# A change to a kernel

A Trainium2 kernel in Tile. Each change is traced through the code before it is run; then its result is given, and at the end why.

## The inputs

From the reference program:

~~~python
kernel_name = 'mk_decoder_postln_d4_seqx_r8_d5ea24'
~~~

The reference program's inputs, by name, type and shape:

~~~text
x: float32 [32, 64, 128]
ctx_1024: float32 [32, 64, 128]
mask_1x1xSxS2_bk0: bool [1, 1, 64, 64]
mask_Bx1x1xS2_ik0: int32 [32, 1, 1, 64]
mask_1x1xSxS2_ik0: int32 [1, 1, 64, 64]
L0_attn_wq: float32 [128, 128]
L0_attn_bq: float32 [128]
L0_attn_wk: float32 [128, 128]
L0_attn_bk: float32 [128]
L0_attn_wv: float32 [128, 128]
L0_attn_bv: float32 [128]
L0_attn_wo: float32 [128, 128]
L0_attn_bo: float32 [128]
L0_xattn_Wq_c: float32 [128, 128]
L0_xattn_bq_c: float32 [128]
L0_xattn_Wk_s: float32 [128, 128]
L0_xattn_bk_s: float32 [128]
L0_xattn_Wv_s: float32 [128, 128]
L0_xattn_bv_s: float32 [128]
L0_xattn_Wq_s: float32 [128, 128]
L0_xattn_bq_s: float32 [128]
L0_xattn_Wk_c: float32 [128, 128]
L0_xattn_bk_c: float32 [128]
L0_xattn_Wv_c: float32 [128, 128]
L0_xattn_bv_c: float32 [128]
L0_xattn_Wg: float32 [128, 256]
L0_xattn_bg: float32 [128]
L0_ffn_wqkv: float32 [2, 128, 1536]
L0_ffn_q_scale: float32 [2, 64]
L0_ffn_k_scale: float32 [2, 64]
L0_ffn_wo: float32 [2, 512, 128]
L0_ffn_ln_g: float32 [2, 128]
L0_ffn_ln_b: float32 [2, 128]
L0_ffn_w1: float32 [2, 128, 682]
L0_ffn_b1: float32 [2, 682]
L0_ffn_w2: float32 [2, 341, 128]
L0_ffn_b2: float32 [2, 128]
L1_attn_wq: float32 [1024, 128]
L1_attn_w_kv_down: float32 [64, 128]
L1_attn_w_k_up: float32 [1024, 64]
L1_attn_w_v_up: float32 [1024, 64]
L1_attn_wo: float32 [128, 1024]
L1_xattn_Wq: float32 [128, 128]
L1_xattn_Wk: float32 [128, 128]
L1_xattn_Wv: float32 [128, 128]
L1_xattn_Wo: float32 [128, 128]
L1_xattn_bo: float32 [128]
L1_ffn_Wr: float32 [8, 128]
L1_ffn_br: float32 [8]
L1_ffn_W1: float32 [8, 512, 128]
L1_ffn_b1: float32 [8, 512]
L1_ffn_W2: float32 [8, 128, 512]
L1_ffn_b2: float32 [8, 128]
L2_attn_Wq: float32 [128, 128]
L2_attn_bq: float32 [128]
L2_attn_Wk: float32 [128, 128]
L2_attn_bk: float32 [128]
L2_attn_Wv: float32 [128, 128]
L2_attn_bv: float32 [128]
L2_attn_Wo: float32 [128, 128]
L2_attn_bo: float32 [128]
L2_xattn_Wq: float32 [128, 128]
L2_xattn_bq: float32 [128]
L2_xattn_Wk: float32 [128, 128]
L2_xattn_bk: float32 [128]
L2_xattn_Wv: float32 [128, 128]
L2_xattn_bv: float32 [128]
L2_xattn_Wo: float32 [128, 128]
L2_xattn_bo: float32 [128]
L2_ffn_gate_w: float32 [128, 8]
L2_ffn_gate_b: float32 [8]
L2_ffn_w1: float32 [8, 128, 512]
L2_ffn_b1: float32 [8, 512]
L2_ffn_w2: float32 [8, 512, 128]
L2_ffn_b2: float32 [8, 128]
L3_attn_Wq: float32 [128, 128]
L3_attn_bq: float32 [128]
L3_attn_Wk: float32 [128, 128]
L3_attn_bk: float32 [128]
L3_attn_Wv: float32 [128, 128]
L3_attn_bv: float32 [128]
L3_attn_Wo: float32 [128, 128]
L3_attn_bo: float32 [128]
L3_attn_token_positions: int32 [256]
L3_xattn_Wq: float32 [128, 128]
L3_xattn_bq: float32 [128]
L3_xattn_Wk: float32 [128, 128]
L3_xattn_bk: float32 [128]
L3_xattn_Wv: float32 [128, 128]
L3_xattn_bv: float32 [128]
L3_ffn_kernel: bfloat16 [128, 128]
L3_ffn_input_scale: float32 [1]
L3_ffn_kernel_scale: float32 [1]
L3_ffn_bias: bfloat16 [128]
~~~

## The kernel

This version passes the check below. Parts that the changes do not touch are left out, as marked.

~~~python
import math
from contextlib import ExitStack
import ml_dtypes
import numpy as np
import concourse.bass as bass
import concourse.tile as tile
from concourse import mybir
from concourse._compat import with_exitstack
F32 = mybir.dt.float32
BF16 = mybir.dt.bfloat16
I32 = mybir.dt.int32
U8 = mybir.dt.uint8
U32 = mybir.dt.uint32
AF = mybir.ActivationFunctionType
ALU = mybir.AluOpType
AX = mybir.AxisListType
P = 128
B, S, D = 32, 64, 128
NT = B * S
NBLK = 4
TB = NT // NBLK
BPB = B // NBLK
TPB = TB // P
# ... lines 24 to 32 stand in the diff
MASKED = -float(2.0**66)
EPS = 1e-5
def _constants():
# ... lines 36 to 39 left out
    c["ident2"] = (p[:, None] % 64 == p[None, :] % 64).astype(f)
    q, k = p % 64, np.arange(64)
    c["causal"] = np.where(k[None, :] <= q[:, None], f(0), f(MASKED)).astype(f)
    c["head4"] = ((p[:, None] % 32) // 8 == np.arange(4)[None, :]).astype(f)
# ... lines 44 to 52 stand in the diff
        (f(2.0) * np.arange(4, dtype=f) / f(8) * f(math.log(10000.0))).astype(f)
    )
    th3 = pos[:, None] * (f(1.0) / f(10000.0) ** (np.arange(0, 8, 2, dtype=f) / f(8)))
    for name, th in (("r0", th0), ("r3", th3)):
        th = th.astype(f)[:, (p % 8) // 2].T
        cos, sin = np.cos(th), np.sin(th) * sgn8
        s8 = f(1.0 / math.sqrt(8))
# ... lines 60 to 68 left out
    half = np.arange(0, 64, 2, dtype=f)
    base = (half + f(0.4 * 64)) / f(1.4 * 64)
# ... lines 71 to 90 left out
        self.rows, self.n, self.at, self.pieces = rows, 0, {}, []
# ... lines 92 to 94 left out
        self.at[name] = (self.n, a.shape[1], a.shape[0])
# ... lines 96 to 102 left out
def _packs(i):
# ... lines 104 to 106 left out
    def pack(name, **pieces):
        packs[name] = pk = _Pack(P)
        for n, a in pieces.items():
# ... lines 110 to 116 stand in the diff
    def attn8(name, pre, names, rope=False, bias=True, out=True):
        wq, wk, wv, wo = (np.asarray(i[pre + n]) for n in names[:3] + (names[3] if out else names[2],))
        pc = dict(wq=wq.T, wk=wk.T, wv=wv.T)
# ... lines 120 to 166 left out
    row = lambda v: np.asarray(v).reshape(1, -1)
# ... lines 168 to 183 left out
    at = {n: pk.at for n, pk in packs.items()}
# ... lines 185 to 210 left out
def bc(ap, axis, n):
    ap = ap.unsqueeze(axis)
    shape = list(ap.shape)
    shape[axis] = n
    return ap.to_broadcast(shape)
# ... lines 216 to 218 left out
    def at(self, step, place, f):
        self.work.setdefault((step, place), []).append(f)
# ... lines 221 to 224 left out
class Decoder:
    def __init__(self, ctx, tc, ins, at, out):
        self.tc, self.nc, self.ins, self.at, self.out = tc, tc.nc, ins, at, out
        pool = lambda name, **k: ctx.enter_context(tc.tile_pool(name=name, bufs=1, **k))
        self.keep, self.work = pool("keep"), None
# ... lines 230 to 236 stand in the diff
        n = 1024 if tag == "S" else 512
        return self.psum.tile([P, n], F32, tag=tag, name=name, bufs=self.BUFS8[tag])
    def sb(self, shape, tag, bufs, dt=F32):
        return self.work.tile(shape, dt, tag=tag, name=tag, bufs=bufs)
    def q2(self, shape, name, dt=F32):
        return self.work.tile(shape, dt, tag="q2", name=name, bufs=self.NQ[0])
    def q4(self, shape, name, dt=F32):
        return self.work.tile(shape, dt, tag="q4", name=name, bufs=self.NQ[1])
    def const(self, shape, name, dt=F32, bufs=1):
        return self.keep.tile(shape, dt, tag=name, name=name, bufs=bufs)
    def once(self, shape, name, dt=F32):
        return self.sb(shape, name, 1, dt)
    def load(self, tile_, src):
        self.nc.sync.dma_start(tile_, src)
    ROTATING = dict(
# ... lines 252 to 254 left out
    def load_pack(self, name):
        n = self.ins[name].shape[1]
        tag, bufs = self.ROTATING.get(name, ("w_" + name, 1))
        t = self.keep.tile([P, n], F32, tag=tag, name="w_" + name, bufs=bufs)
        src = self.ins[name]
        if src.shape[0] == 1:
            src = src[0].partition_broadcast(P)
        self.load(t[:, :n], src)
        return {k: t[:r if r > 1 else P, o : o + w] for k, (o, w, r) in self.at[name].items()}
    def mm(self, out, lhsT, rhs, start=True, stop=True):
        self.nc.tensor.matmul(out, lhsT=lhsT, rhs=rhs, start=start, stop=stop)
    def tt(self, out, a, b, op, eng=None):
        (eng or self.nc.vector).tensor_tensor(out=out, in0=a, in1=b, op=op)
# ... lines 268 to 280 stand in the diff
            if b == 0:
                self.rows = self.load_pack("rows")
# ... lines 283 to 292 left out
        self.alibi = self.const([P, 2048], "alibi", BF16)
# ... lines 294 to 297 left out
        self.ident = self.c["ident"]
        self.ident2 = self.const([P, P], "ident2", BF16)
        nc.vector.tensor_copy(self.ident2, self.c["ident2"])
        self.identb = self.const([P, P], "identb", BF16)
        nc.vector.tensor_copy(self.identb, self.c["ident"])
        self.causal = self.const([P, 64], "causal", BF16)
# ... lines 304 to 315 stand in the diff
        for n in range(2):
            v = self.const([P, BPB, 8, 2, 9], f"v8_{n}")
            nc.gpsimd.memset(v, 0.0)
# ... lines 319 to 334 stand in the diff
        nc.gpsimd.tensor_scalar(r[:, :n], var, EPS, None, ALU.add)
        self.tt(r[:, :n], r[:, :n], self.nhalf[:, :n], ALU.pow, nc.gpsimd)
        return r
    def layernorm(self, z, last=False):
        nc = self.nc
        st = self.sb([P, TPB, 6], "bnst", 3)
# ... lines 341 to 353 left out
    def transposed(self, x):
        ps = self.ps("M", "xTps")
        for t in range(TPB):
            self.nc.tensor.transpose(ps[:, t * P : (t + 1) * P], x[:, t, :], self.ident)
        xT = self.const([P, TB], "xT", bufs=6)
        self.nc.scalar.copy(xT, ps)
        return xT
    def residual(self, x, row):
# ... lines 362 to 368 stand in the diff
        for t in range(TPB):
# ... lines 370 to 376 stand in the diff
                eng.tensor_scalar(
                    x[:, t, :], z[:, t, :], mv[:, t, 0:1], r[:, t : t + 1], ALU.subtract, ALU.mult
                )
        else:
            nb = self.sb([P, TPB], "nb", 3)
# ... lines 382 to 388 stand in the diff
            self.nc.tensor.transpose(ps[:, t * P : (t + 1) * P], self.xt[blk][:, t, :], self.ident)
        xT = self.const([P, TB], "xT", bufs=6)
        self.nc.scalar.copy(xT, ps)
        self.xT[blk] = xT
# ... lines 393 to 445 left out
        ps = self.ps8("S", "s8")
# ... lines 447 to 476 left out
    def attn8_turn(self, pr):
        flat = pr.rearrange("p h k -> p (h k)")
        out = []
        for h in range(2):
            ps = self.ps8("G", "ptps").rearrange("p (n q) -> p n q", q=P)
            for j in range(4):
                c = (4 * h + j) * P
                self.nc.tensor.transpose(ps[:, j, :], flat[:, c : c + P], self.ident)
            o = self.q2([P, 4, P], "pT")
# ... lines 486 to 492 stand in the diff
        def start():
            w = setup["w"] = self.w[name]
            setup["row"] = row
            if has_out and "bv" in w:
                ps = self.ps8("G", "bvps")
                self.mm(ps[:, 0:D], w["bv"].to_broadcast([P, P]), w["wo"])
                setup["row"] = self.sb([P, D], "borow", 2)
                self.tt(setup["row"], ps[:, 0:D], row, ALU.add)
            if rope is None and "bq" in w:
# ... lines 502 to 508 stand in the diff
            m, gg = divmod(n, 2)
            blk, pp = divmod(m, 2)
            prs[n] = self.attn8_scores(blk, pp, gg, prep[blk][0], mask)
        def turn(n):
            pTs[n] = self.attn8_turn(prs.pop(n))
        def values(n):
# ... lines 515 to 540 left out
        def turn_a(m):
            ps = self.ps8("G", "aT")
            a = os_.pop(m)
            for i in range(2):
                nc.tensor.transpose(ps[:, i * P : (i + 1) * P], a[:, i, :], self.ident)
            aT = self.sb([P, 2, P], "aT", 2)
            nc.scalar.copy(aT, ps[:, 0:256].rearrange("p (n q) -> p n q", q=P))
            os_[m] = aT
        def out(m):
# ... lines 550 to 554 left out
            if has_out:
                ps = self.ps8("G", "y8")
                aT = os_.pop(m)
                for j in range(2):
                    self.mm(ps[:, j * D : (j + 1) * D], aT[:, j, :], setup["w"]["wo"])
                self.tt(z, ps[:, 0:256].rearrange("p (t d) -> p t d", d=D), x, ALU.add)
# ... lines 561 to 584 stand in the diff
        st, cols = [{} for _ in range(NBLK)], {}
        def start():
            w = self.w[name]
            for n, b, f in (("hbg", "bg", 0.5), ("bqc", "bqc", s), ("bqs", "bqs", s)):
                cols[n] = self.once([P, 1], "c_" + n)
                nc.vector.tensor_scalar(cols[n], w[b], f, None, ALU.mult)
        def project(blk):
            w = self.w[name]
            xT, cT = self.xT[blk], self.ctxT[blk]
# ... lines 594 to 601 left out
        def values(blk):
            w = self.w[name]
            xT, cT = self.xT[blk], self.ctxT[blk]
# ... lines 605 to 612 left out
        def score(blk):
# ... lines 614 to 664 left out
        for blk in range(NBLK):
# ... lines 666 to 688 left out
        ps = self.ps8("S", "s64")
# ... lines 690 to 740 left out
        st = {}
        ys = {}
        def start(i):
            st[i] = project(i)
# ... lines 745 to 750 left out
        def score(i):
            (q, k), v = st[i]
            st[i] = (self.scores64(q, k, nh), v)
# ... lines 754 to 758 left out
        def values(i):
            pTs, v = st[i]
            st[i] = self.values64(pTs, v)
        def out(i):
            oT = st.pop(i)
            if i % 2 == 0:
                ys[i // 2] = self.ps8("G", "y64")
            y = ys[i // 2][:, (i % 2) * D : (i % 2 + 1) * D]
            w = wo(i)
            for m in range(nh):
                self.mm(y, oT[m // 4][:, m % 4, :], w[:, m * D : (m + 1) * D], m == 0, m == nh - 1)
            if i % 2:
                done(i, ys.pop(i // 2)[:, 0:256].rearrange("p (t d) -> p t d", d=D))
# ... lines 772 to 779 left out
        cur, tabs = {}, []
        def tables():
            for l in range(2):
                t = self.once([P, 256], f"xtab{l}")
                self.tt(t, self.c["xpos"], self.rows[f"qk{l}"], ALU.mult)
                tabs.append(t.rearrange("p (c s d) -> p c s d", c=2, d=64))
# ... lines 786 to 829 left out
        def turn(t1):
            qk = []
            for c in range(2):
                d = self.q2([P, 4, P], f"qk{c}")
                self.turned64(t1[:, 8 * c : 8 * c + 8, :], d)
                qk.append([d])
            return qk
# ... lines 837 to 907 left out
    def latent_attn(self, sp, base, name):
        nc = self.nc
        tab = self.c["r1"].rearrange("p (c s d) -> p c s d", c=2, d=64)
        lats, zs = {}, {}
# ... lines 912 to 943 left out
        def turn(qk):
            out = []
            for c in range(2):
                d = [self.q2([P, 4, P], f"qk{c}") for _ in range(2)]
                for h in range(2):
                    self.turned64(qk[c][:, 8 * h : 8 * h + 8, :], d[h])
                out.append(d)
            return out
        def done(i, y):
# ... lines 953 to 960 left out
        for blk in range(NBLK):
            sp.at(base + 4 * blk - 1, 7, lambda blk=blk: latent(blk))
            sp.at(base + 4 * blk + 9, 3, lambda blk=blk: self.turn_x(blk))
    def route(self, blk, wr, br, oh, gate=None):
        nc = self.nc
        ps = self.ps8("G", "rps")[:, 0 : TPB * 8].rearrange("p (t e) -> p t e", e=8)
# ... lines 967 to 972 left out
        if gate is not None:
# ... lines 974 to 980 left out
            nc.vector.tensor_reduce(mx, lg, AX.X, ALU.max)
        rank = bc(self.c["rank8"], 1, TPB)
        self.tt(lg, lg, bc(mx, 2, 8), ALU.is_equal)
        self.tt(lg, lg, rank, ALU.mult)
# ... lines 985 to 1066 stand in the diff
            ends = [self.once([P, 8], f"ends{i}") for i in range(2)]
            cur = size
            for i, n in enumerate((1, 2, 4)):
                new = ends[i % 2]
# ... lines 1071 to 1108 stand in the diff
            for c in range(4):
                self.mm(ps[:, c, :], wt[:, c * P : (c + 1) * P], st[j])
            h = self.q2([P, 4, P], "hs")
# ... lines 1112 to 1118 left out
        def second(j):
            h, wt = st.pop(j), wts.pop(j)
            ps = self.ps8("G", "yps")
            for c in range(4):
# ... lines 1123 to 1216 stand in the diff
            for c in range(4):
# ... lines 1218 to 1256 stand in the diff
        for r in range(2):
            self.load(m8[64 * r : 64 * r + 64, :], self.ins["m1"])
        self.mask1 = self.const([P, S], "mask1", BF16)
# ... lines 1260 to 1269 left out
        self.mask3 = self.const([P, B // 2, S], "mask3", BF16)
# ... lines 1271 to 1292 left out
    def to_e4m3fn(self, dst, v, n):
        nc = self.nc
        m = self.q2([P, n], "em")
        nc.vector.tensor_scalar(m.bitcast(I32), v.bitcast(I32), 0x7F800000, None, ALU.bitwise_and)
        nc.vector.tensor_scalar(m, m, 2.0**-6, 1.5 * 2.0**20, ALU.max, ALU.mult)
        self.tt(v, v, m, ALU.add)
# ... lines 1299 to 1305 stand in the diff
        def weights():
            kin = self.once([P, D], "kin", BF16)
            self.load(kin, self.ins["l3f_k"])
# ... lines 1309 to 1315 left out
        def rounded(blk):
            xb = self.q2([P, TB], "xb", BF16)
            nc.scalar.copy(xb, self.xT[blk])
            q = xq[blk] = self.q2([P, TB], "xq", BF16)
            self.to_e4m3fn(q, self.quotient(xb, k["in"], TB), TB)
        def product(blk):
# ... lines 1322 to 1327 left out
            self.tt(yb, yb, bc(k["bias"], 1, TPB), ALU.add)
            z = self.q2([P, TPB, D], "z")
# ... lines 1330 to 1341 stand in the diff
    k.setup()
    rows = k.rows
    x, c = (lambda b: k.xT[b]), (lambda b: k.ctxT[b])
    s8 = 1.0 / math.sqrt(8)
# ... lines 1346 to 1353 stand in the diff
    k.local_transformer(sp, n, ("l0f0", "l0f1"))
    late(sp, n + 9, "l0f1")
# ... lines 1356 to 1388 stand in the diff
        tc.manual_schedule(engines={mybir.EngineType.PE}),
    ):
        sp.run()
def kernel(**inputs):
    import concourse.bacc as bacc
    from concourse.bass_utils import run_bass_kernel_spmd
    arrays, at = _host(inputs)
    nc = bacc.Bacc("TRN2", target_bir_lowering=False, num_devices=1)
    ins = {
# ... lines 1398 to 1405 left out
~~~

## The check

Each version is built for the chip and then run in the instruction-level simulator with its race detector on. The run must end, and the outputs must be finite and agree with the reference within bounds. A version can fail by a data race, a semaphore race, a deadlock, NaN or inf, wrong values, a read of memory that it has not written, or a refusal by the build. The simulator fills memory that was never written with NaN and refuses most reads of bytes that still belong to an earlier tile. Tile gives a tile its slot at its first write; tiles of one tag take their slots in the order in which the code first writes them, while other ready work may be reordered; a deadlock over slots is found when the kernel is built.

## Change 1, to the kernel above

~~~diff
--- before.py
+++ after.py
@@ -24,9 +24,9 @@
 CAP = 80
 NEXP = 8
 NTT = NT // P
-HT = NTT // 2
-HTL = HT + NEXP - 1
-SLOTS = HTL * P
+NTL = NTT + NEXP - 1
+XR = D + 4
+SORTED = NEXP * NT + NEXP * P - P
 EROW = 2 * 4 * P + 4 + P
 HID = 341
 HCH = ((0, 128), (128, 128), (256, 85))
@@ -44,9 +44,12 @@
     c["shift"] = ((p[:, None] + 1 == p[None, :]) & (p[None, :] % 64 != 0)).astype(f)
     c["tri"] = (p[:, None] <= p[None, :]).astype(f)
     c["rank8"] = np.broadcast_to(f(8) - np.arange(8, dtype=f), (P, 8))
-    c["ebase"] = np.broadcast_to(np.arange(8, dtype=f) * f(CAP), (P, 8))
-    c["first"] = np.broadcast_to(np.arange(HTL, dtype=f) * f(P), (P, HTL))
-    c["row"] = p[:, None].astype(f)
+    e = np.arange(8, dtype=f)
+    c["base1"] = np.broadcast_to((e * f(NT) - f(1)) / f(P), (P, 8))
+    c["base2"] = np.broadcast_to((e * f(CAP) - f(1)) / f(P), (P, 8))
+    c["last2"] = np.broadcast_to(e * f(CAP) + f(CAP - 1), (P, 8))
+    c["first"] = np.broadcast_to(np.arange(NTL, dtype=f) * f(P), (P, NTL))
+    c["token"] = (np.arange(NTT)[None, :] * P + p[:, None]).astype(f)
     pos = np.arange(S, dtype=f)
     sgn8 = np.where(p % 2 == 0, f(-1), f(1))[:, None]
     th0 = pos[:, None] / np.exp(
@@ -110,7 +113,7 @@
             pk.add(n, a)
     cst = _constants()
     first = ("ident", "ident2", "causal", "head4", "r0")
-    late = ("first", "row", "ebase", "rank8", "tri")
+    late = ("first", "base1", "base2", "last2", "token", "rank8", "tri")
     pack("const0", **{n: cst[n] for n in first})
     pack("const1", **{n: v for n, v in cst.items() if n not in first + late})
     pack("const2", **{n: cst[n] for n in late})
@@ -230,7 +233,7 @@
         self.psum = None
     BUFS = dict(S=2, PT=2, O=1, Y=1, M=2)
     BUFS8 = dict(S=2, G=4)
-    NQ = (27, 10)
+    NQ = (26, 10)
     def ps(self, tag, name):
         return self.psum.tile([P, 512], F32, tag=tag, name=name, bufs=self.BUFS[tag])
     def ps8(self, tag, name):
@@ -268,13 +271,13 @@
     def setup(self):
         nc = self.nc
         self.c = self.load_pack("const0")
-        self.xt, self.xT = [], []
+        self.xt, self.xT, self.xfull = [], [], [None] * NBLK
         w = {}
         w["l0a"] = self.load_pack("l0a")
         for b in range(NBLK):
             xT = self.const([P, TB], "xT", bufs=6)
             self.load(xT, self.ins["xT"][:, b * TB : (b + 1) * TB])
-            x = self.const([P, TPB, D], "x", bufs=6)
+            x = self.const([P, TPB, XR], "x", bufs=6)[:, :, 0:D]
             self.load(x, self.ins["x"][:, b * TPB : (b + 1) * TPB, :])
             self.xT.append(xT)
             self.xt.append(x)
@@ -304,12 +307,11 @@
         nc.vector.tensor_copy(self.causal, self.c["causal"])
         self.ones = self.const([P, P], "ones")
         nc.gpsimd.memset(self.ones, 1.0)
-        self.sorted_x, self.sorted_y, self.chosen_x, self.chosen_y = (
-            [self.tc.dram_tile([n, D], F32, name=f"{name}{h}") for h in range(2)]
-            for n, name in (
-                (SLOTS, "sorted_x"), (SLOTS, "sorted_y"), (NEXP * CAP, "chosen_x"), (NEXP * CAP, "chosen_y"),
-            )
-        )
+        self.tokens = self.const([P, NTT], "tokens", I32)
+        nc.vector.tensor_copy(self.tokens, self.c["token"])
+        self.sorted_x = self.tc.dram_tile([SORTED, XR], F32, name="sorted_x")
+        self.chosen_x = self.tc.dram_tile([NEXP * CAP, XR], F32, name="chosen_x")
+        self.token_y = [self.tc.dram_tile([NT, D], F32, name=f"token_y{i}") for i in range(2)]
         self.nhalf = self.const([P, 64], "nhalf")
         nc.gpsimd.memset(self.nhalf, -0.5)
         self.v8 = []
@@ -319,16 +321,22 @@
             nc.gpsimd.memset(v[0:64, :, :, 0, 8:9], 1.0)
             nc.gpsimd.memset(v[64:128, :, :, 1, 8:9], 1.0)
             self.v8.append(v)
-    def clear(self):
+    def clear(self, sp, first):
         self.cleared = []
-        zero = self.q2([P, 4, D], "zero")
-        self.nc.gpsimd.memset(zero, 0.0)
-        for dst in self.sorted_x + self.chosen_x:
-            n = dst.shape[0] // P
-            v = dst.rearrange("(p n) d -> p n d", n=n)
-            for g in range(0, n, 4):
-                m = min(4, n - g)
-                self.cleared.append(self.nc.sync.dma_start(v[:, g : g + m, :], zero[:, 0:m, :]).ins)
+        zero = {}
+        def start():
+            z = zero[0] = self.q2([P, 3, XR], "zero")
+            self.nc.gpsimd.memset(z, 0.0)
+            self.nc.gpsimd.memset(z.bitcast(I32)[:, :, D : D + 1], 1 << 16)
+        def part(dst, o, n, m, d):
+            v = dst[o : o + P * n * m, :].rearrange("(p n m) d -> p n m d", n=n, m=m)
+            i = self.nc.sync.dma_start(v, bc(zero[0][:, 0:m, 0:d], 1, n))
+            self.cleared.append(i.ins)
+        sp.at(first, 7, start)
+        parts = [(self.sorted_x, i * P * 15, 5, 3, XR) for i in range(9)]
+        parts += [(self.chosen_x, 0, 5, 1, XR), (self.token_y[1], 0, 16, 1, D)]
+        for i, p in enumerate(parts):
+            sp.at(first + 1 + 2 * i, 7, lambda p=p: part(*p))
     def rstd(self, var, n):
         nc = self.nc
         r = self.sb([P, TPB], "rstd", 4)
@@ -362,7 +370,7 @@
         r = self.q2([P, TPB, D], "resid")
         self.tt(r, x, bc(row, 1, TPB), ALU.add, self.nc.gpsimd)
         return r
-    def norm(self, blk, z, pool=True):
+    def norm(self, blk, z, pool=True, number=False):
         nc = self.nc
         st = self.sb([P, TPB, 6], "bnst", 3)
         mv = self.sb([P, TPB, 2], "bnmv", 3)
@@ -370,7 +378,10 @@
             nc.vector.bn_stats(st[:, t, :], z[:, t, :])
             nc.vector.bn_aggr(mv[:, t, :], st[:, t, :])
         r = self.rstd(mv[:, :, 1], TPB)
-        x = self.const([P, TPB, D], "x", bufs=6)
+        full = self.const([P, TPB, XR], "x", bufs=6)
+        x = full[:, :, 0:D]
+        if number:
+            nc.gpsimd.tensor_copy(full.bitcast(I32)[:, :, D], self.tokens[:, blk * TPB : (blk + 1) * TPB])
         if pool is None or pool:
             eng = nc.gpsimd if pool else nc.vector
             for t in range(TPB):
@@ -382,7 +393,7 @@
             nc.vector.scalar_tensor_tensor(nb, mv[:, :, 0], -1.0, r[:, 0:TPB], ALU.mult, ALU.mult)
             for t in range(TPB):
                 nc.scalar.activation(x[:, t, :], z[:, t, :], AF.Identity, bias=nb[:, t : t + 1], scale=r[:, t : t + 1])
-        self.xt[blk], self.xT[blk] = x, None
+        self.xt[blk], self.xT[blk], self.xfull[blk] = x, None, full
     def turn_x(self, blk):
         ps = self.ps8("G", "xTps")
         for t in range(TPB):
@@ -486,7 +497,7 @@
             self.nc.scalar.copy(o, ps)
             out.append(o)
         return out
-    def attn8(self, sp, at, name, src=None, rope=None, scale=1.0, row=None, mask=(None, None), has_out=True, prep_at={}):
+    def attn8(self, sp, base, name, src=None, rope=None, scale=1.0, row=None, mask=(None, None), has_out=True, number=False):
         nc = self.nc
         src = src or (lambda b: self.xT[b])
         setup, prep, prs, pTs, os_, zs, rs = {}, {}, {}, {}, {}, {}, {}
@@ -502,7 +513,7 @@
                 setup["bqs"] = self.sb([P, 1], "bqs", 2)
                 nc.vector.tensor_scalar(setup["bqs"], w["bq"], scale, None, ALU.mult)
         def prepare(blk, i):
-            if blk not in prep:
+            if i == 0:
                 prep[blk] = self.attn8_prep(blk, setup["w"], src, rope, scale, setup.get("bqs"))
             prep[blk][1][i]()
         def score(n):
@@ -561,24 +572,20 @@
             else:
                 self.tt(z, os_.pop(m), x, ALU.add, nc.gpsimd)
             if i == 1:
-                self.norm(blk, zs.pop(blk))
-        sp.at(min(at) - 4, 3, start)
-        for blk, first in enumerate(at):
-            steps = prep_at.get(blk, [None] * 3)
+                self.norm(blk, zs.pop(blk), None if number and blk == NBLK - 1 else True, number)
+        sp.at(base - 4, 3, start)
+        for blk in range(NBLK):
             for i in range(3):
-                step, place = steps[i] or (first - 4 + i, 4)
-                sp.at(step, place, lambda blk=blk, i=i: prepare(blk, i))
-            for u in range(4):
-                n = 4 * blk + u
-                sp.at(first + u, 0, lambda n=n: score(n))
-                sp.at(first + u + 2, 2, lambda n=n: turn(n))
-                sp.at(first + u + 2, 5, lambda n=n: values(n))
-            for u in range(2):
-                m = 2 * blk + u
-                if has_out:
-                    sp.at(first + 2 * u + 4, 1, lambda m=m: turn_a(m))
-                sp.at(first + 2 * u + 4, 3, lambda m=m: out(m))
-            sp.at(first + 8, 6, lambda blk=blk: self.turn_x(blk))
+                sp.at(base + 4 * blk - 4 + i, 4, lambda blk=blk, i=i: prepare(blk, i))
+            sp.at(base + 4 * blk + 8, 6, lambda blk=blk: self.turn_x(blk))
+        for n in range(4 * NBLK):
+            sp.at(base + n, 0, lambda n=n: score(n))
+            sp.at(base + n + 2, 2, lambda n=n: turn(n))
+            sp.at(base + n + 2, 5, lambda n=n: values(n))
+        for m in range(2 * NBLK):
+            if has_out:
+                sp.at(base + 2 * m + 4, 1, lambda m=m: turn_a(m))
+            sp.at(base + 2 * m + 4, 3, lambda m=m: out(m))
     def gated_xattn(self, sp, base, name):
         nc = self.nc
         s = 1.0 / math.sqrt(D)
@@ -985,82 +992,89 @@
         rk = self.sb([P, TPB], "rmx", 4)
         nc.vector.tensor_reduce(rk, lg, AX.X, ALU.max)
         self.tt(oh, rank, bc(rk, 2, 8), ALU.is_equal)
-    def expert_slots(self, n):
+    def expert_slot(self, n):
         if not hasattr(self, "slots_w"):
             self.slots_w = [self.keep.tile([P, 3 * EROW], F32, tag="wbig", name=f"wexp{i}", bufs=2) for i in range(2)]
-            self.used_w = 0
-        t = self.slots_w[self.used_w // 3 % 2]
-        o = self.used_w % 3 * EROW
-        self.used_w += 1
+            self.taken_w = self.freed_w = 0
+        assert self.taken_w < self.freed_w + 6
+        t = self.slots_w[self.taken_w // 3 % 2]
+        o = self.taken_w % 3 * EROW
+        self.taken_w += 1
         return t[:, o : o + n]
-    def ranks(self, oh):
-        nc = self.nc
-        ohf = oh.rearrange("p t e -> p (t e)")
+    def free_slot(self):
+        self.freed_w += 1
+    def rank(self, st, blk, base):
+        nc = self.nc
+        t = slice(blk * TPB, (blk + 1) * TPB)
+        oh = st["oh"][:, t, :].rearrange("p t e -> p (t e)")
+        n = TPB * NEXP
         ps = self.ps8("G", "inc")
-        n = HT * NEXP
-        v = lambda a: a.rearrange("p (t e) -> p t e", e=8)
-        self.mm(ps[:, 0:n], self.c["tri"], ohf)
-        self.mm(ps[:, n : 2 * n], self.ones, ohf)
-        inc, tot = v(ps[:, 0:n]), v(ps[:, n : 2 * n])
-        sums = [self.once([P, HT, 8], f"sums{i}") for i in range(2)]
-        tots = self.once([P, HT, 8], "tots")
-        nc.scalar.copy(tots, tot)
-        cur = tots
-        for i, m in enumerate((1, 2, 4)):
-            new = sums[i % 2]
-            nc.gpsimd.tensor_copy(new[:, 0:m, :], cur[:, 0:m, :])
-            self.tt(new[:, m:HT, :], cur[:, m:HT, :], cur[:, 0 : HT - m, :], ALU.add)
-            cur = new
-        pos = self.once([P, HT, 8], "pos")
-        self.tt(pos, inc, tots, ALU.subtract)
-        self.tt(pos, pos, cur, ALU.add)
-        return pos, cur[:, HT - 1, :]
-    def slots(self, pos, oh, first):
-        nc = self.nc
-        self.tt(pos, pos, bc(first, 1, HT), ALU.add)
-        self.tt(pos, pos, oh, ALU.mult)
-        slot = self.once([P, HT], "slot_f")
-        nc.vector.tensor_reduce(slot, pos, AX.X, ALU.add)
-        at = self.sb([P, HT], "slot", 2, U32)
-        nc.vector.tensor_scalar(at, slot, -1.0, None, ALU.add)
-        return at
-    def scatter(self, dst, blks, at, bound=None):
-        done = []
-        for t in range(HT):
-            i = self.nc.gpsimd.indirect_dma_start(
-                dst, bass.IndirectOffsetOnAxis(at[:, t : t + 1], 0), self.xt[blks[t // TPB]][:, t % TPB, :], None,
-                bounds_check=bound, oob_is_err=False,
-            )
-            for d in done:
-                self.tc.declare_no_dep(i.ins, d, reason="rows of different tokens")
-            self.after(i.ins, self.cleared)
-            done.append(i.ins)
-        return done
+        self.mm(ps[:, 0:n], self.c["tri"], oh, True, False)
+        for i in range(1, TPB):
+            self.mm(ps[:, 8 * i : n], self.ones, oh[:, 0 : n - 8 * i], False, False)
+        if blk:
+            self.mm(ps[:, 0:n], self.ones, bc(st["sum"], 1, TPB), False, False)
+        self.mm(ps[:, 0:n], self.ones, bc(base, 1, TPB), False, True)
+        return ps[:, 0:n].rearrange("p (t e) -> p t e", e=8)
+    def tally(self, st, blk):
+        nc = self.nc
+        oh = st["oh"][:, blk * TPB : (blk + 1) * TPB, :].rearrange("p t e -> p e t")
+        new = self.sb([P, 8], "esum", 3)
+        nc.vector.tensor_reduce(new, oh, AX.X, ALU.add)
+        if blk:
+            self.tt(new, new, st["sum"], ALU.add)
+        st["sum"] = new
+    def rows_of(self, st, blk, pos):
+        nc = self.nc
+        oh = st["oh"][:, blk * TPB : (blk + 1) * TPB, :]
+        own = self.sb([P, TPB, 8], "own", 2)
+        self.tt(own, pos, oh, ALU.mult)
+        slot = self.sb([P, TPB], "slot_f", 2)
+        nc.vector.tensor_reduce(slot, own, AX.X, ALU.add)
+        at = st["at", blk] = self.sb([P, TPB], "slot", 3, U32)
+        nc.vector.tensor_copy(at, slot)
+    def scatter(self, dst, src, at, done, behind, bound):
+        i = self.nc.gpsimd.indirect_dma_start(
+            dst, bass.IndirectOffsetOnAxis(at, 0), src, None, bounds_check=bound, oob_is_err=False
+        ).ins
+        for d in done:
+            self.tc.declare_no_dep(i, d, reason="rows of different tokens")
+        self.after(i, behind)
+        done.append(i)
     def after(self, ins, done):
         dep = mybir.DependencyInfo(mybir.DependencyClass.Sync, mybir.DependencyReason.DATA)
         for d in done:
             self.tc.add_manual_dep(ins, d.name, dep, reason="rows of all tokens")
     def load_after(self, tile_, src, done):
         self.after(self.nc.sync.dma_start(tile_, src).ins, done)
-    def gather(self, dst, src, at, t, bound=None):
-        self.nc.gpsimd.indirect_dma_start(
-            dst, None, src, bass.IndirectOffsetOnAxis(at[:, t : t + 1], 0), bounds_check=bound, oob_is_err=False
+    def spread_block(self, st, blk, t, dst, bound):
+        self.scatter(
+            dst, self.xfull[blk][:, t, :], st["at", blk][:, t : t + 1], st["done"], self.cleared, bound
         )
-    def sorted_experts(self, sp, half, name, routed, places, back):
-        nc = self.nc
-        blks = (2 * half, 2 * half + 1)
-        sx, sy = self.sorted_x[half], self.sorted_y[half]
-        k, wts, xg, st, ys = {}, {}, {}, {}, {}
-        def route(i):
-            if i == 0:
-                k["oh"] = self.sb([P, HT, 8], "oh_all", 2)
-            w = self.w[name]
-            self.route(blks[i], w["wr"], self.rows["l1f_br"], k["oh"][:, i * TPB : (i + 1) * TPB, :])
-        def begin():
-            oh = k["oh"]
-            pos, count = self.ranks(oh)
+    def sorted_experts(self, sp, name, ready, tiles, back):
+        nc = self.nc
+        k = dict(done=[], y=[])
+        wts, xg, st, ys, z = {}, {}, {}, {}, {}
+        AHEAD = 6
+        def route(blk):
+            if blk == 0:
+                k["oh"] = self.once([P, NTT, 8], "oh_all")
+            self.route(
+                blk, self.w[name]["wr"], self.rows["l1f_br"], k["oh"][:, blk * TPB : (blk + 1) * TPB, :]
+            )
+        def place(blk):
+            self.rows_of(k, blk, self.rank(k, blk, self.c["base1"]))
+            if blk < NBLK - 1:
+                self.tally(k, blk)
+        def scatter(blk, t):
+            self.spread_block(k, blk, t, self.sorted_x, None)
+        def tables():
+            ps = self.ps8("G", "cnt")
+            self.mm(ps[:, 0:8], self.ones, k["sum"], True, False)
+            for t in range(NTT - TPB, NTT):
+                self.mm(ps[:, 0:8], self.ones, k["oh"][:, t, :], False, t == NTT - 1)
             whole = self.once([P, 8], "whole", I32)
-            nc.vector.tensor_scalar(whole, count, 127.0, None, ALU.add)
+            nc.vector.tensor_scalar(whole, ps[:, 0:8], 127.0, None, ALU.add)
             nc.vector.tensor_scalar(whole, whole, 7, 7, ALU.logical_shift_right, ALU.logical_shift_left)
             size = self.once([P, 8], "size")
             nc.vector.tensor_copy(size, whole)
@@ -1071,38 +1085,39 @@
                 nc.vector.tensor_copy(new[:, 0:n], cur[:, 0:n])
                 self.tt(new[:, n:8], cur[:, n:8], cur[:, 0 : 8 - n], ALU.add)
                 cur = new
-            first = self.once([P, 8], "firsts")
-            self.tt(first, cur, size, ALU.subtract)
-            k["at"] = self.slots(pos, oh, first)
-            done = self.scatter(sx, blks, k["at"])
-            past = self.once([P, HTL, 8], "past")
-            self.tt(past, bc(cur, 1, HTL), bc(self.c["first"], 2, 8), ALU.is_le)
-            ex = self.once([P, HTL], "expert")
+            past = self.once([P, NTL, 8], "past")
+            self.tt(past, bc(cur, 1, NTL), bc(self.c["first"], 2, 8), ALU.is_le)
+            table = k["table"] = self.once([P, 2, NTL], "tiles", I32)
+            ex = self.once([P, NTL], "expert")
             nc.vector.tensor_reduce(ex, past, AX.X, ALU.add)
-            nc.vector.tensor_scalar(ex, ex, float(NEXP - 1), float(P), ALU.min, ALU.mult)
-            k["rows"] = self.sb([P, HTL], "wrows", 2, U32)
-            nc.vector.tensor_scalar(k["rows"], ex, self.c["row"], None, ALU.add)
+            nc.vector.tensor_scalar(table[:, 0, :], ex, float(NEXP - 1), float(P), ALU.min, ALU.mult)
+            jump = self.once([P, 8], "jump")
+            nc.vector.tensor_scalar(jump, size, -1.0, float(NT), ALU.mult, ALU.add)
+            self.tt(past, past, bc(jump, 1, NTL), ALU.mult)
+            nc.vector.tensor_reduce(ex, past, AX.X, ALU.add)
+            self.tt(table[:, 1, :], ex, self.c["first"], ALU.add)
             for j in range(AHEAD):
                 weights(j)
-            for g in range(0, HTL, 4):
-                n = min(4, HTL - g)
-                xg[g // 4] = t = self.q2([P, 4, D], "xsorted")
-                self.load_after(t[:, 0:n, :], sx[g * P : (g + n) * P, :].rearrange("(n p) d -> p n d", p=P), done)
-        AHEAD = 5
+            for j in range(NTL):
+                if j % 3 == 0:
+                    xg[j // 3] = self.q2([P, 3, XR], "xsorted")
+                row = number(1, j, SORTED - P)
+                self.load_after(xg[j // 3][:, j % 3, :], self.sorted_x[bass.ds(row, P), :], k["done"])
+        def number(i, j, most):
+            return nc.values_load(
+                k["table"][0:1, i, j : j + 1], engines=[mybir.EngineType.SP], min_val=0, max_val=most,
+                skip_runtime_bounds_check_because="experts are at most 7 and a tile's rows follow from counts of all tokens",
+            )
         def weights(j):
-            if j < HTL:
-                wts[j] = self.expert_slots(EROW)
-                self.gather(wts[j], self.ins["l1f_w"], k["rows"], j)
-        def turn(g):
-            n = min(4, HTL - 4 * g)
-            t = xg.pop(g)
+            if j < NTL:
+                wts[j] = self.expert_slot(EROW)
+                self.load(wts[j], self.ins["l1f_w"][bass.ds(number(0, j, (NEXP - 1) * P), P), :])
+        def turn(j):
             ps = self.ps8("G", "xsT")
-            for i in range(n):
-                nc.tensor.transpose(ps[:, i * P : (i + 1) * P], t[:, i, :], self.ident)
-            xT = self.q2([P, 4, P], "xsT")
-            nc.scalar.copy(xT[:, 0:n, :], ps[:, 0 : n * P].rearrange("p (n q) -> p n q", q=P))
-            for i in range(n):
-                st[4 * g + i] = xT[:, i, :]
+            nc.tensor.transpose(ps[:, 0:P], xg[j // 3][:, j % 3, 0:D], self.ident)
+            xT = self.sb([P, P], "xsT", 3)
+            nc.scalar.copy(xT, ps[:, 0:P])
+            st[j] = xT
         def hidden(j):
             ps = self.ps8("G", "hps").rearrange("p (c n) -> p c n", n=P)
             wt = wts[j]
@@ -1123,94 +1138,92 @@
                 self.mm(ps[:, 0:D], h[:, c, :], wt[:, (4 + c) * P : (5 + c) * P], c == 0, c == 3)
             if j % 4 == 0:
                 ys[j // 4] = self.q2([P, 4, D], "ysorted")
-            y = ys[j // 4]
-            self.tt(y[:, j % 4, :], ps[:, 0:D], wt[:, 8 * P + 4 :], ALU.add)
-            if j % 4 == 3 or j == HTL - 1:
-                g, n = j // 4 * 4, j % 4 + 1
-                self.load(sy[g * P : (g + n) * P, :].rearrange("(n p) d -> p n d", p=P), y[:, 0:n, :])
+            y = ys[j // 4][:, j % 4, :]
+            self.tt(y, ps[:, 0:D], wt[:, 8 * P + 4 :], ALU.add)
+            at = xg[j // 3].bitcast(U32)[:, j % 3, D : D + 1]
+            self.scatter(self.token_y[0], y, at, k["y"], [], NT - 1)
+            self.free_slot()
             weights(j + AHEAD)
         def tile_(j):
             if j == 0:
                 turn(0)
-            if j % 4 == 2 and j + 2 < HTL:
-                turn(j // 4 + 1)
+                turn(1)
+            if j + 2 < NTL:
+                turn(j + 2)
             hidden(j)
             if j:
                 second(j - 1)
-            if j == HTL - 1:
+            if j == NTL - 1:
                 second(j)
-        def rows_back(i):
-            b = blks[i]
-            z = self.q2([P, TPB, D], "z")
+        def rows_back():
+            for b in range(NBLK):
+                z[b] = self.q2([P, TPB, D], "z")
+                self.load_after(z[b], self.token_rows(0, b), k["y"])
+        def added(b):
+            self.tt(z[b], z[b], self.xt[b], ALU.add)
+            self.norm(b, z.pop(b), False)
+        for b in range(NBLK):
+            sp.at(ready[b], 7, lambda b=b: route(b))
+            sp.at(*((ready[b] + 1, 0.5) if b < NBLK - 1 else (ready[b], 8)), lambda b=b: place(b))
             for t in range(TPB):
-                self.gather(z[:, t, :], sy, k["at"], i * TPB + t)
-            self.tt(z, z, self.xt[b], ALU.add)
-            self.norm(b, z, False)
-        for i in range(2):
-            sp.at(routed[i], 7, lambda i=i: route(i))
-            sp.at(back, 0.3, lambda i=i: rows_back(i))
-            sp.at(back + 1, 6, lambda i=i: self.turn_x(blks[i]))
-        sp.at(routed[1] + 1, 3.2, begin)
-        for j, (step, place) in enumerate(places):
-            sp.at(step, place, lambda j=j: tile_(j))
-    def capacity_experts(self, sp, half, name, routed, places, back):
-        nc = self.nc
-        blks = (2 * half, 2 * half + 1)
-        cx, cy = self.chosen_x[half], self.chosen_y[half]
+                at = (ready[b] + 1 + t // 2, 2 + t % 2 * 3) if b < NBLK - 1 else (ready[b], 8)
+                sp.at(*at, lambda b=b, t=t: scatter(b, t))
+            sp.at(*back[b], lambda b=b: added(b))
+            sp.at(back[b][0], back[b][1] + 0.1, lambda b=b: self.turn_x(b))
+        sp.at(ready[3], 8.1, tables)
+        for j, at in enumerate(tiles):
+            sp.at(*at, lambda j=j: tile_(j))
+        sp.at(tiles[-1][0], tiles[-1][1] + 0.05, rows_back)
+    def token_rows(self, i, b):
+        return self.token_y[i][b * TB : (b + 1) * TB, :].rearrange("(t p) d -> p t d", p=P)
+    def capacity_experts(self, sp, name, ready, fetched, tiles, back):
+        nc = self.nc
+        k = dict(done=[], y=[])
+        wts, xg, st, ys, z = {}, {}, {}, {}, {}
+        AHEAD = 6
         NS = NEXP * CAP
-        k, wts, xg, st, hs, ys = {}, {}, {}, {}, {}, {}
-        AHEAD = 5
-        groups = ((0, 1, 2), (3, 4, 5), (6, 7))
-        def route(i):
-            if i == 0:
-                k["oh"] = self.sb([P, HT, 8], "oh_all", 2)
-                k["gate"] = self.sb([P, HT], "gate_all", 2)
-            t = slice(i * TPB, (i + 1) * TPB)
-            self.route(blks[i], self.w[name]["wr"], self.rows["l2f_br"], k["oh"][:, t, :], k["gate"][:, t])
-        def begin():
-            oh = k["oh"]
-            pos, count = self.ranks(oh)
-            if half == 0:
-                self.taken = self.once([P, 8], "taken")
-                nc.vector.tensor_copy(self.taken, count)
-            else:
-                self.tt(pos, pos, bc(self.taken, 1, HT), ALU.add)
-            over = self.once([P, HT, 8], "over")
-            nc.vector.tensor_scalar(over, pos, float(CAP), 65536.0, ALU.is_gt, ALU.mult)
-            self.tt(pos, pos, over, ALU.add)
-            k["at"] = self.slots(pos, oh, self.c["ebase"])
-            for e in range(AHEAD):
-                weights(e)
-            done = self.scatter(cx, blks, k["at"], NS - 1)
-            for g in range(2):
-                xg[g] = self.q2([P, 4, D], "chosen")
-                self.load_after(xg[g][0:CAP], cx[4 * g * CAP : 4 * (g + 1) * CAP, :].rearrange("(e p) d -> p e d", p=CAP), done)
+        def route(blk):
+            if blk == 0:
+                k["oh"] = self.once([P, NTT, 8], "oh_all")
+                k["gate"] = self.once([P, NTT], "gate_all")
+            t = slice(blk * TPB, (blk + 1) * TPB)
+            self.route(blk, self.w[name]["wr"], self.rows["l2f_br"], k["oh"][:, t, :], k["gate"][:, t])
+        def place(blk):
+            ps = self.rank(k, blk, self.c["base2"])
+            over = self.sb([P, TPB, 8], "over", 2)
+            self.tt(over, ps, bc(self.c["last2"], 1, TPB), ALU.is_gt)
+            pos = self.sb([P, TPB, 8], "pos", 2)
+            nc.vector.scalar_tensor_tensor(pos, over, 65536.0, ps, ALU.mult, ALU.add)
+            self.rows_of(k, blk, pos)
+            if blk < NBLK - 1:
+                self.tally(k, blk)
+        def scatter(blk, t):
+            self.spread_block(k, blk, t, self.chosen_x, NS - 1)
+        def loads():
+            v = self.chosen_x.rearrange("(e p) d -> p e d", p=CAP)
+            for g in range(0, NEXP, 3):
+                n = min(3, NEXP - g)
+                xg[g // 3] = self.q2([P, 3, XR], "chosen")
+                self.load_after(xg[g // 3][0:CAP, 0:n, :], v[:, g : g + n, :], k["done"])
         def weights(e):
             if e < NEXP:
-                w = wts[e] = self.expert_slots(8 * P + D)
+                w = wts[e] = self.expert_slot(8 * P + D)
                 self.load(w[:, 0 : 4 * P], self.ins[name + "_w1"][e])
                 self.load(w[:, 4 * P : 8 * P].rearrange("p (c d) -> p c d", d=P), self.ins[name + "_w2"][e])
                 self.load(w[0:CAP, 8 * P :], self.ins[name + "_b2"][0, e * D : (e + 1) * D].partition_broadcast(CAP))
-        def turn(g):
-            t = xg.pop(g)
+        def turn(e):
             ps = self.ps8("G", "xsT")
-            for i in range(4):
-                nc.tensor.transpose(ps[:, i * CAP : (i + 1) * CAP], t[0:CAP, i, :], self.ident[0:CAP, 0:CAP])
-            xT = self.q2([P, 4, CAP], "xsT")
-            nc.scalar.copy(xT, ps[:, 0 : 4 * CAP].rearrange("p (n q) -> p n q", q=CAP))
-            for i in range(4):
-                st[4 * g + i] = xT[:, i, :]
+            nc.tensor.transpose(ps[:, 0:CAP], xg[e // 3][0:CAP, e % 3, 0:D], self.ident[0:CAP, 0:CAP])
+            st[e] = self.sb([P, P], "xsT", 3)[:, 0:CAP]
+            nc.scalar.copy(st[e], ps[:, 0:CAP])
         def hidden(e):
             hp = self.ps8("G", "hps")[:, 0 : 4 * CAP].rearrange("p (c n) -> p c n", n=CAP)
             for c in range(4):
                 self.mm(hp[:, c, :], wts[e][:, c * P : (c + 1) * P], st[e])
-            g = [g for g in groups if e in g][0]
-            if e == g[0]:
-                hs[g] = self.q4([P, len(g), 4, CAP], "hs")
-            h = st[e] = hs[g][:, e - g[0]]
+            h = self.q2([P, 4, CAP], "hs")
             self.tt(h, hp, bc(self.w[name]["b1"][:, 4 * e : 4 * e + 4], 2, CAP), ALU.add)
-            if e == g[-1]:
-                nc.scalar.activation(hs[g], hs[g], AF.Gelu_apprx_tanh)
+            nc.scalar.activation(h, h, AF.Gelu_apprx_tanh)
+            st[e] = h
         def second(e):
             h, w = st.pop(e), wts.pop(e)
             ep = self.ps8("G", "eps")[0:CAP, 0:D]
@@ -1218,39 +1231,48 @@
                 self.mm(ep, h[:, c, :], w[:, (4 + c) * P : (5 + c) * P], c == 0, c == 3)
             if e % 4 == 0:
                 ys[e // 4] = self.q2([P, 4, D], "eo")
-            y = ys[e // 4]
-            self.tt(y[0:CAP, e % 4, :], ep, w[0:CAP, 8 * P :], ALU.add)
-            if e % 4 == 3:
-                self.load(cy[(e - 3) * CAP : (e + 1) * CAP, :].rearrange("(e p) d -> p e d", p=CAP), y[0:CAP])
+            y = ys[e // 4][0:CAP, e % 4, :]
+            self.tt(y, ep, w[0:CAP, 8 * P :], ALU.add)
+            at = xg[e // 3].bitcast(U32)[0:CAP, e % 3, D : D + 1]
+            self.scatter(self.token_y[1], y, at, k["y"], self.cleared, NT - 1)
+            self.free_slot()
             weights(e + AHEAD)
-        def tile_(j):
-            if j in (0, 2):
-                turn(j // 2)
-            order = ((0,), (1,), (2,), (3, 0), (4, 1), (5, 2), (6, 3), (7, 4))
-            for i, e in enumerate(order[j]):
-                (second if i else hidden)(e)
-            if j == NEXP - 1:
-                for e in (5, 6, 7):
-                    second(e)
-        def rows_back(i):
-            b = blks[i]
-            y = self.q2([P, TPB, D], "ychosen")
-            nc.gpsimd.memset(y, 0.0)
-            z = self.q2([P, TPB, D], "z")
+        def tile_(e):
+            if e == 0:
+                turn(0)
+                turn(1)
+            if e + 2 < NEXP:
+                turn(e + 2)
+            hidden(e)
+            if e:
+                second(e - 1)
+            if e == NEXP - 1:
+                second(e)
+        def rows_back():
+            for b in range(NBLK):
+                z[b] = self.q2([P, TPB, D], "z")
+                self.load_after(z[b], self.token_rows(1, b), k["y"])
+        def added(b):
             for t in range(TPB):
-                n = i * TPB + t
-                self.gather(y[:, t, :], cy, k["at"], n, NS - 1)
+                n = b * TPB + t
                 nc.vector.scalar_tensor_tensor(
-                    z[:, t, :], y[:, t, :], k["gate"][:, n : n + 1], self.xt[b][:, t, :], ALU.mult, ALU.add
+                    z[b][:, t, :], z[b][:, t, :], k["gate"][:, n : n + 1], self.xt[b][:, t, :], ALU.mult, ALU.add
                 )
-            self.norm(b, z, False)
-        for i in range(2):
-            sp.at(routed[i], 7, lambda i=i: route(i))
-            sp.at(back, 0.3, lambda i=i: rows_back(i))
-            sp.at(back + 1, 6, lambda i=i: self.turn_x(blks[i]))
-        sp.at(routed[1] + 1, 3.2, begin)
-        for j, (step, place) in enumerate(places):
-            sp.at(step, place, lambda j=j: tile_(j))
+            self.norm(b, z.pop(b), False)
+        for e in range(AHEAD):
+            sp.at(*fetched, lambda e=e: weights(e))
+        for b in range(NBLK):
+            sp.at(ready[b], 7, lambda b=b: route(b))
+            sp.at(*((ready[b] + 1, 0.5) if b < NBLK - 1 else (ready[b], 8)), lambda b=b: place(b))
+            for t in range(TPB):
+                at = (ready[b] + 1 + t // 2, 2 + t % 2 * 3) if b < NBLK - 1 else (ready[b], 8)
+                sp.at(*at, lambda b=b, t=t: scatter(b, t))
+            sp.at(*back[b], lambda b=b: added(b))
+            sp.at(back[b][0], back[b][1] + 0.1, lambda b=b: self.turn_x(b))
+        sp.at(ready[3], 8.1, loads)
+        for e, at in enumerate(tiles):
+            sp.at(*at, lambda e=e: tile_(e))
+        sp.at(tiles[-1][0], tiles[-1][1] + 0.05, rows_back)
     def masks(self):
         nc = self.nc
         m8 = self.q2([P, S], "m1_u8", U8)
@@ -1299,7 +1321,7 @@
         self.tt(v, v, m, ALU.subtract)
         nc.vector.tensor_scalar(m, v, 7.3e35, 0.0, ALU.mult, ALU.mult)
         self.tt(dst, v, m, ALU.add)
-    def fp8_linear(self, sp, at):
+    def fp8_linear(self, sp, base):
         nc = self.nc
         k, xq = {}, {}
         o = self.out.rearrange("(t p) d -> p t d", p=P)
@@ -1330,12 +1352,10 @@
             self.tt(z, yb, self.xt[blk], ALU.add)
             self.norm(blk, z, None)
             nc.sync.dma_start(o[:, blk * TPB : (blk + 1) * TPB, :], self.xt[blk])
-        sp.at(min(at) - 8, 6, weights)
-        for blk, step in enumerate(at):
-            sp.at(step, 7, lambda blk=blk: rounded(blk))
-            sp.at(step + 1, 7, lambda blk=blk: product(blk))
-def spread(step, counts):
-    return [(step + i, 0.5 + 5.0 * (j + 0.5) / n) for i, n in enumerate(counts) for j in range(n)]
+        sp.at(base - 8, 6, weights)
+        for blk in range(NBLK):
+            sp.at(base + 4 * blk, 7, lambda blk=blk: rounded(blk))
+            sp.at(base + 4 * blk + 1, 7, lambda blk=blk: product(blk))
 @with_exitstack
 def decoder_kernel(ctx: ExitStack, tc: tile.TileContext, ins, at, out):
     k = Decoder(ctx, tc, ins, at, out)
@@ -1346,8 +1366,8 @@
     late = lambda sp, step, name: sp.at(step, 0, lambda: k.w.update({name: k.load_pack(name)}))
     sp = Steps()
     sp.at(18, 7, k.masks)
-    sp.at(20, 7, k.clear)
-    k.attn8(sp, (0, 4, 8, 12), "l0a", rope=k.c["r0"], row=rows["l0a_bo"], mask=("all", "causal"))
+    k.clear(sp, 34)
+    k.attn8(sp, 0, "l0a", rope=k.c["r0"], row=rows["l0a_bo"], mask=("all", "causal"))
     k.gated_xattn(sp, 14, "l0x")
     late(sp, 14, "l2x")
     n = 14 + 9
@@ -1356,33 +1376,27 @@
     k.latent_attn(sp, n + 32, "l1a")
     late(sp, n + 28, "l1a")
     n = n + 48
-    k.attn8(sp, (n, n + 4, n + 8, n + 12), "l1x", c, scale=s8, row=rows["l1x_bo"], mask=("all", "mask1"))
-    k.sorted_experts(sp, 0, "l1f", (n + 8, n + 12), spread(n + 17, (2, 3, 4, 4, 2)), n + 22)
-    n = n + 24
-    soon = lambda step: [(step, 7), (step, 7.1), (step, 7.2)]
-    then = lambda step: [(step - 1, 7), None, None]
-    k.attn8(
-        sp, (n, n + 4, n + 17, n + 21), "l2a", scale=s8, row=rows["l2a_bo"], mask=("heads", "alibi"),
-        prep_at={0: soon(n - 1)},
-    )
-    late(sp, n, "l3a")
-    k.sorted_experts(sp, 1, "l1f", (n - 8, n - 4), spread(n + 1, (2,) * 7 + (1,)), n + 9)
-    at = (n + 9, n + 13, n + 26, n + 30)
-    k.attn8(sp, at, "l2x", c, scale=s8, row=rows["l2x_bo"], prep_at={b: then(at[b]) for b in range(NBLK)})
-    late(sp, n + 32, "l3x")
-    k.capacity_experts(sp, 0, "l2f", (n + 17, n + 21), spread(n + 26, (2,) * 4), n + 30)
-    n = n + 34
-    k.attn8(
-        sp, (n, n + 4, n + 17, n + 21), "l3a", rope=k.c["r3"], row=rows["l3a_bo"], mask=("all", "causal"),
-        prep_at={b: [(n + o, 7), (n + o + 1, 4), (n + o + 2, 4)] for b, o in ((0, -3), (2, 14))},
-    )
-    k.capacity_experts(sp, 1, "l2f", (n, n + 4), spread(n + 9, (2,) * 4), n + 13)
-    at = (n + 9, n + 13, n + 26, n + 30)
-    k.attn8(
-        sp, at, "l3x", c, scale=s8, row=rows["l3x_bv"], mask=("batch", "mask3"), has_out=False,
-        prep_at={b: then(at[b]) for b in range(NBLK)},
-    )
-    k.fp8_linear(sp, [a + 8 for a in at])
+    k.attn8(sp, n, "l1x", c, scale=s8, row=rows["l1x_bo"], mask=("all", "mask1"), number=True)
+    ready = [n + 8 + 4 * b for b in range(NBLK)]
+    n = n + 21
+    tiles = [(n, 0.1 + 0.1 * j) for j in range(NTL)]
+    n = n + 4
+    back = [(n - 2, 5), (n - 1, 5), (n, 6), (n + 1, 6)]
+    k.sorted_experts(sp, "l1f", ready, tiles, back)
+    k.attn8(sp, n, "l2a", scale=s8, row=rows["l2a_bo"], mask=("heads", "alibi"))
+    k.attn8(sp, n + 16, "l2x", c, scale=s8, row=rows["l2x_bo"], number=True)
+    late(sp, n + 12, "l3a")
+    late(sp, n + 28, "l3x")
+    n = n + 16
+    ready = [n + 8 + 4 * b for b in range(NBLK)]
+    n = n + 21
+    tiles = [(n, 0.1 + 0.1 * j) for j in range(NEXP)]
+    n = n + 4
+    back = [(n - 2, 5), (n - 1, 5), (n, 6), (n + 1, 6)]
+    k.capacity_experts(sp, "l2f", ready, (n - 14, 7), tiles, back)
+    k.attn8(sp, n, "l3a", rope=k.c["r3"], row=rows["l3a_bo"], mask=("all", "causal"))
+    k.attn8(sp, n + 16, "l3x", c, scale=s8, row=rows["l3x_bv"], mask=("batch", "mask3"), has_out=False)
+    k.fp8_linear(sp, n + 16 + 9)
     with (
         tc.tile_pool(name="work", bufs=1) as k.work,
         tc.tile_pool(name="psum", bufs=1, space=bass.MemoryType.PSUM) as k.psum,
~~~

### Trace

1. Inventory, in diff order.
 - Constants: NTL = 16+7 = 23, XR = 132, SORTED = 16384+1024-128 = 17280. `ebase`/`row` give way to `base1`, `base2`, `last2`, `token`.
 - The `late` pack list names the new constants. NQ[0] goes 27 to 26.
 - `setup`: tag "x" tiles become [P,4,132], with a view of 0:128. `tokens` I32 is added, and DRAM tiles `sorted_x`, `chosen_x`, `token_y[0..1]`.
 - `clear`: split into timed DMAs from a zero tile.
 - `norm`: writes a token number in column D. `xfull` is added.
 - `attn8`: takes `base`, and `prep_at` is gone.
 - Experts: slot counting, `rank`, `tally`, `rows_of`, `scatter`, register-addressed loads, scatter back by token.
 - `fp8_linear` and the top-level schedule: new bases.

2. Clearing. Nine parts of P*15 = 1920 rows give 17280 = SORTED. `chosen_x` is 128*5 = 640 and `token_y[1]` is 128*16 = 2048. The source `bc(zero[0][:, 0:m, 0:d], 1, n)` has shape [P,n,m,d], matching the view. `memset(z, 0.0)` covers all 132 columns, then column D gets 65536. `token_y[0]` is not cleared, but each token has exactly one sorted row and its scatter writes it. Sizes agree.

3. Ranks. n = 4*8 = 32. The first matmul has start=True over the whole 32 columns. For i=1 the output is 8:32 and the input 0:24; for i=3 it is 24:32 from 0:8. All later ones accumulate in one bank and the last stops. `base1` summed over 128 rows gives e*2048-1; for e=7 that is 14335, and 14335/128 is exact in fp32. An inclusive rank of 1 gives row e*2048. For `base2`, the last kept slot is e*80+79, and `is_gt` against `last2` keeps it. The arithmetic closes.

4. Tile table. Past all ends, the expert is min(8,7) = 7 and the row is j*128 + 16384 - total. The smallest total is 2048; at j=22 the row is 2816+16384-2048 = 17152 = SORTED-P. The last tile fits, and its rows hold the number 65536, above NT-1, so the scatter back drops them. `tables` sums `k["sum"]` (blocks 0 to 2, tallied by `place`) plus tiles 12 to 15, so the count is whole.

5. Weight slots. Six `weights` calls take 0 to 5 and `assert taken < freed + 6` holds. Each `second` frees one, then takes one while j+6 < 23. Sorted ends at 23 taken and 23 freed; capacity starts at (n-14, 7), long after. The count holds.

6. Register loads. `number` reads `table[0:1, i, j:j+1]`, written by vector ops earlier in `tables`. The internals of `values_load` and its register demand are not printed; nothing is concluded from them.

7. Does every byte that the token scatter reads have a writer? `norm` allocates `full = self.const([P, TPB, XR], "x", bufs=6)`. `x = full[:, :, 0:D]` takes the normalised values, columns 0 to 127. `full.bitcast(I32)[:, :, D]` takes the numbers, column 128. No printed line writes columns 129, 130 and 131. `spread_block` passes `self.xfull[blk][:, t, :]`, which is 132 columns and includes those three.

8. Could an older occupant of the slot have filled them? `setup` allocates [P,TPB,XR] under "x" and loads only the [:, :, 0:D] view; every `norm` writes the same columns, at most plus D. Tag "x" keeps its own six slots. The tail is thus never initialised, and even leftover bytes would belong to an earlier tile. For blk=0, t=0 at step ready[0]+1, place 2, the indirect DMA reads 12 such bytes per partition. Later compute and index readers take only 0:D and D:D+1, so the NaN would not reach a product, but the read happens anyway. `self.cleared` orders only the destination and supplies nothing for the source.

9. Schedule of the layer after the experts. Let b0 be the l1x base. ready[3] = b0+20, tiles run at b0+21, n becomes b0+25, and `back[0]` = (n-2, 5) = (b0+23, 5), with `turn_x(0)` at 5.1. `attn8` l2a has base b0+25, so `prepare(0, i)` lands at (b0+21,4), (b0+22,4), (b0+23,4). All three precede `turn_x(0)`. `src` is `self.xT[b]`, which still holds the turned output of l1x. The old code avoided this with `prep_at={0: soon(n - 1)}`, after its turn at (n-1, 6).

10. Is any part of that preparation late enough? The body of `attn8_prep` and `Steps.run` are left out, but the three calls are the only printed ones and (step, place) is the plain key. Block 1 prepares from (b0+25,4), after its turn at (b0+24,5.1); block 2 from b0+29 after b0+25; block 3 from b0+33 after b0+26. Only block 0 is stale. The same pattern recurs at l3a with `back[0]` = (n-2,5). The reads are tracked against the old tile, so this is no race but a finite value error in 512 tokens.

11. Scatter back. `y` is [P,D] with an index of [P,1], and `token_y[0]` gets distinct rows; padding indexes are out of bounds and dropped. `declare_no_dep` pairs touch distinct tokens. Per the Trainium skill's page "DMA: Bandwidth & Descriptors", a DMA that reads what an earlier one wrote needs a wait on its completion. `load_after(z[b], ..., k["y"])` adds an edge to every scatter, and the sorted loads use `k["done"]`; both are covered.

12. Deadlock on q2. Eight `xsorted` tiles, four `z`, and rotating `hs` and `ysorted` fit in 26 as far as printed; the other holders are not all visible, so no total is formed.

13. Weighing. Two faults stand: the scatter's read of columns 129 to 131, which nothing writes, on every schedule; and the stale xT for block 0 of l2a and l3a. The first is met at the l1f scatter, well before any output is compared. Should DMA copies of unwritten padding be tolerated, wrong values would follow. The forecast is a stop on the read of unwritten memory.

Verdict before the run: it reads memory that it has not written, or goes out of bounds (chance of passing: 9 in 100).

### Result

The version read memory that it had not written, or went out of bounds.

~~~text
RuntimeError: Attempt to read data for sbuf tensor x_8874 (id: 1121) accessed memory that's partially uninitialized
~~~

## Trying a fix

Step 7 found it: `x_8874` (id 1121) is a tag "x" tile from `norm`, "partially uninitialized" in columns 129 to 131. Each numbered tile needs its tail written. The stale block-0 preparation of steps 9 and 10 is mended too: both `back[0]` entries must precede place 4 of step n-4.

~~~diff
--- before.py
+++ after.py
@@ -383,4 +383,5 @@
         if number:
             nc.gpsimd.tensor_copy(full.bitcast(I32)[:, :, D], self.tokens[:, blk * TPB : (blk + 1) * TPB])
+            nc.gpsimd.memset(full[:, :, D + 1 : XR], 0.0)
         if pool is None or pool:
             eng = nc.gpsimd if pool else nc.vector
@@ -1382,5 +1383,5 @@
     tiles = [(n, 0.1 + 0.1 * j) for j in range(NTL)]
     n = n + 4
-    back = [(n - 2, 5), (n - 1, 5), (n, 6), (n + 1, 6)]
+    back = [(n - 4, 3.5), (n - 1, 5), (n, 6), (n + 1, 6)]
     k.sorted_experts(sp, "l1f", ready, tiles, back)
     k.attn8(sp, n, "l2a", scale=s8, row=rows["l2a_bo"], mask=("heads", "alibi"))
@@ -1393,5 +1394,5 @@
     tiles = [(n, 0.1 + 0.1 * j) for j in range(NEXP)]
     n = n + 4
-    back = [(n - 2, 5), (n - 1, 5), (n, 6), (n + 1, 6)]
+    back = [(n - 4, 3.5), (n - 1, 5), (n, 6), (n + 1, 6)]
     k.capacity_experts(sp, "l2f", ready, (n - 14, 7), tiles, back)
     k.attn8(sp, n, "l3a", rope=k.c["r3"], row=rows["l3a_bo"], mask=("all", "causal"))
~~~

All 132 columns of a scattered row now have a writer, with no new space. `rows_back` runs at place 2.35 or 0.85 of step n-4, so `added(0)` at 3.5 and `turn_x(0)` at 3.6 follow it and precede the preparation at 4. The moved emission changes slot order slightly. The larger risk is a race or wrong values in the scatters and register-addressed loads, which the first stop hid. Chance of passing: 66 in 100.

The patched version passed the check.

The run confirms that the read is gone and that the order and values pass in the simulator; the patched version was not run on a chip. The patch cures the fault at the cost of eight small Pool memsets. By the printed lines, `XR = D + 1` would also leave no column of a scattered row without a writer; it was not run. "must precede place 4" is too strong: a later base for l2a and l3a also serves. Neither `back` hunk was tested alone.

## Why change 1 failed

The rule is that of the check: every byte that a DMA such as this scatter reads out of a tile needs a writer, padding included. The message names only the tile; the columns and the reading scatter follow from the printed code, and the pass with the tail written bears them out. Before the change, an "x" tile was `[P, TPB, D]`, and the load in `setup` and the normalisation in `norm` each filled its whole width.

On a chip the bytes would do no harm by the printed code: later readers of the gathered rows take only `0:D` and `D : D + 1`, and the scatter is a plain copy. Only the checker objects to this fault. A chip run was not run.

The trace in hindsight. Step 7 decided it, and step 8 closed the escape through an older occupant of the slot.

The second fault, steps 9 and 10, was not reached by the failing run. The printed schedule supports it: `prepare(0, 0)` for l2a at (b0+21, 4), `turn_x(0)` at (b0+23, 5.1). The patched version does not have it: `(n - 4, 3.5)` puts `turn_x(0)` at (b0+21, 3.6), before place 4. No run shows the wrong values, and the reading rests in part on `attn8_prep` and `Steps.run`, left out.

Step 6 (`values_load`) and step 12 (space in q2) drew no conclusion from left-out lines. The pass shows that the patched version builds and runs with both; it gives no count of registers or of q2 tiles in use.

To carry over. When a tile is widened to carry an extra field and a DMA then moves the whole row, count the columns that each writer fills against the width that the DMA reads, padding included.
